# Rebalancing the first sweep: six gathered tiles per unit instead of seven, full count spans closed every seventh unit, and the schedule, index ranges and scratch placement that follow

A Trainium2 kernel in raw Bass, reviewed for correctness before it was run.

## The reference

~~~python
import numpy as np
import jax
import jax.numpy as jnp
def _softmax(x, axis=-1):
    return jax.nn.softmax(x, axis=axis)
def _gelu(x):
    return jax.nn.gelu(x, approximate=True)
def _silu(x):
    return jax.nn.silu(x)
def _sigmoid(x):
    return jax.nn.sigmoid(x)
def _layernorm(x, axis=-1, eps=1e-05):
    m = jnp.mean(x, axis=axis, keepdims=True)
    v = jnp.var(x, axis=axis, keepdims=True)
    return (x - m) / jnp.sqrt(v + eps)
def _scatter_add(tgt, idx, src, axis=0):
    return tgt.at[idx].add(src)
def _segment_sum(src, seg, n):
    return jax.ops.segment_sum(src, seg, n)
kernel_name = 'mk_gnn_resnorm_d2_gnn_r32_9cefbe'
def setup_inputs(seed: int=0):
    np.random.seed(seed)
    _w = jnp.asarray
    def _rec_inputs():
        import jax
        import jax.numpy as jnp
        _gk = jax.random.key(seed)
        x = -0.0003713 + 1 * jax.random.normal(jax.random.fold_in(_gk, 1), (3125, 128), jnp.float32)
        _s = jax.random.randint(jax.random.fold_in(_gk, 2), (50000,), 0, 3125, jnp.int32)
        _d = jax.random.randint(jax.random.fold_in(_gk, 3), (50000,), 0, 3125, jnp.int32)
        _loop = jnp.arange(3125, dtype=jnp.int32)
        src = jnp.concatenate([_s, _d, _loop])
        dst = jnp.concatenate([_d, _s, _loop])
        _o = jnp.argsort(dst, stable=True)
        src = src[_o]
        dst = dst[_o]
        edge_attr_32 = 0.000189758 + 1.00013 * jax.random.normal(jax.random.fold_in(_gk, 12), (103125, 32), jnp.float32)
        edge_attr_64 = -8.16379e-05 + 0.999858 * jax.random.normal(jax.random.fold_in(_gk, 13), (103125, 64), jnp.float32)
        edge_weight = jax.random.uniform(jax.random.fold_in(_gk, 15), (103125,), jnp.float32, 0.0, 1)
        return (x, src, dst, edge_attr_32, edge_attr_64, edge_weight)
    x, src, dst, edge_attr_32, edge_attr_64, edge_weight = _rec_inputs()
    def _L0_gnn_setup():
        import jax, jax.numpy as jnp
        import numpy as np
        N_NODES = 3125
        N_EDGES = 50000
        D_IN = 128
        D_OUT = 128
        key = jax.random.key(seed)
        k1, k2, k3 = jax.random.split(key, 3)
        x = jax.random.normal(k1, (N_NODES, D_IN), dtype=jnp.float32)
        edge_index = jax.random.randint(k2, (2, N_EDGES), 0, N_NODES, dtype=jnp.int64)
        limit = float(np.sqrt(6.0 / (D_IN + D_OUT)))
        weight = jax.random.uniform(k3, (D_IN, D_OUT), dtype=jnp.float32, minval=-limit, maxval=limit)
        bias = jnp.zeros((D_OUT,), dtype=jnp.float32)
        return {'x': x, 'edge_index': edge_index, 'weight': weight, 'bias': bias}
    _L0_gnn_all = _L0_gnn_setup()
    _L0_gnn_in = {k: v for k, v in _L0_gnn_all.items() if k in ('weight', 'bias')}
    del _L0_gnn_all
    def _L1_gnn_setup():
        import jax, jax.numpy as jnp
        import numpy as np
        N_NODES = 3125
        N_EDGES = 50000
        D = 128
        H = 8
        HD = D // H
        RAD_IN, SPH_IN, HID = (64, 32, 256)
        AVG_NUM_NEIGHBORS = 16.0
        def _mlp(x, w0, b0, w1, b1):
            return jax.nn.silu(x @ w0 + b0) @ w1 + b1
        key = jax.random.key(seed)
        ks = jax.random.split(key, 16)
        def glorot(k, shape):
            fan_in, fan_out = (shape[0], shape[1])
            s = jnp.sqrt(2.0 / (fan_in + fan_out))
            return jax.random.normal(k, shape, dtype=jnp.float32) * s
        return {'node_feats': jax.random.normal(ks[0], (N_NODES, D), dtype=jnp.float32), 'edge_feats': jax.random.normal(ks[1], (N_EDGES, RAD_IN), dtype=jnp.float32), 'chi_scalar': jax.random.normal(ks[2], (N_EDGES, SPH_IN), dtype=jnp.float32), 'cutoffs': jax.random.uniform(ks[3], (N_EDGES,), dtype=jnp.float32), 'senders': jax.random.randint(ks[4], (N_EDGES,), 0, N_NODES, dtype=jnp.int32), 'receivers': jax.random.randint(ks[5], (N_EDGES,), 0, N_NODES, dtype=jnp.int32), 'rad_w0': glorot(ks[6], (RAD_IN, HID)), 'rad_b0': jnp.zeros((HID,), jnp.float32), 'rad_w1': glorot(ks[7], (HID, D)), 'rad_b1': jnp.zeros((D,), jnp.float32), 'sph_w0': glorot(ks[8], (SPH_IN, HID)), 'sph_b0': jnp.zeros((HID,), jnp.float32), 'sph_w1': glorot(ks[9], (HID, D)), 'sph_b1': jnp.zeros((D,), jnp.float32), 'wq': glorot(ks[10], (D, D)), 'wk': glorot(ks[11], (D, D)), 'wv': glorot(ks[12], (D, D))}
    _L1_gnn_all = _L1_gnn_setup()
    _L1_gnn_in = {k: v for k, v in _L1_gnn_all.items() if k in ('rad_w0', 'rad_b0', 'rad_w1', 'rad_b1', 'sph_w0', 'sph_b0', 'sph_w1', 'sph_b1', 'wq', 'wk', 'wv')}
    del _L1_gnn_all
    return {'x': x, 'src': src, 'dst': dst, 'edge_attr_32': edge_attr_32, 'edge_attr_64': edge_attr_64, 'edge_weight': edge_weight, 'L0_gnn_weight': _L0_gnn_in['weight'], 'L0_gnn_bias': _L0_gnn_in['bias'], 'L1_gnn_rad_w0': _L1_gnn_in['rad_w0'], 'L1_gnn_rad_b0': _L1_gnn_in['rad_b0'], 'L1_gnn_rad_w1': _L1_gnn_in['rad_w1'], 'L1_gnn_rad_b1': _L1_gnn_in['rad_b1'], 'L1_gnn_sph_w0': _L1_gnn_in['sph_w0'], 'L1_gnn_sph_b0': _L1_gnn_in['sph_b0'], 'L1_gnn_sph_w1': _L1_gnn_in['sph_w1'], 'L1_gnn_sph_b1': _L1_gnn_in['sph_b1'], 'L1_gnn_wq': _L1_gnn_in['wq'], 'L1_gnn_wk': _L1_gnn_in['wk'], 'L1_gnn_wv': _L1_gnn_in['wv']}
def reference(x, src, dst, edge_attr_32, edge_attr_64, edge_weight, L0_gnn_weight, L0_gnn_bias, L1_gnn_rad_w0, L1_gnn_rad_b0, L1_gnn_rad_w1, L1_gnn_rad_b1, L1_gnn_sph_w0, L1_gnn_sph_b0, L1_gnn_sph_w1, L1_gnn_sph_b1, L1_gnn_wq, L1_gnn_wk, L1_gnn_wv):
    import jax
    import jax.numpy as jnp
    def _L0_gnn_ref(x, edge_index, weight, bias):
        import jax, jax.numpy as jnp
        import numpy as np
        N_NODES = 3125
        N_EDGES = 50000
        D_IN = 128
        D_OUT = 128
        num_nodes = x.shape[0]
        src = edge_index[0]
        dst = edge_index[1]
        deg = jax.ops.segment_sum(jnp.ones_like(src, dtype=x.dtype), src, num_segments=num_nodes)
        deg_safe = jnp.where(deg > 0, deg, jnp.ones_like(deg))
        deg_inv_sqrt = jnp.where(deg > 0, jax.lax.rsqrt(deg_safe), jnp.zeros_like(deg))
        norm = deg_inv_sqrt[src] * deg_inv_sqrt[dst]
        h = x @ weight
        msgs = norm[:, None] * h[src]
        out = jax.ops.segment_sum(msgs, dst, num_segments=num_nodes)
        return out + bias
    def _L1_gnn_ref(node_feats, edge_feats, chi_scalar, cutoffs, senders, receivers, rad_w0, rad_b0, rad_w1, rad_b1, sph_w0, sph_b0, sph_w1, sph_b1, wq, wk, wv):
        import jax, jax.numpy as jnp
        import numpy as np
        N_NODES = 3125
        N_EDGES = 50000
        D = 128
        H = 8
        HD = D // H
        RAD_IN, SPH_IN, HID = (64, 32, 256)
        AVG_NUM_NEIGHBORS = 16.0
        def _mlp(x, w0, b0, w1, b1):
            return jax.nn.silu(x @ w0 + b0) @ w1 + b1
        n_nodes = node_feats.shape[0]
        w_ij = _mlp(edge_feats, rad_w0, rad_b0, rad_w1, rad_b1)
        w_ij = w_ij + _mlp(chi_scalar, sph_w0, sph_b0, sph_w1, sph_b1)
        w_ij = w_ij.reshape(-1, H, HD)
        q = (node_feats @ wq).reshape(-1, H, HD)[receivers]
        k = (node_feats @ wk).reshape(-1, H, HD)[senders]
        alpha = (q * w_ij * k).sum(axis=-1) / jnp.sqrt(jnp.float32(HD))
        alpha = alpha * cutoffs[:, None]
        v = (node_feats @ wv).reshape(-1, H, HD)[senders]
        out = jax.ops.segment_sum(alpha[..., None] * v, receivers, num_segments=n_nodes) / AVG_NUM_NEIGHBORS
        return out.reshape(n_nodes, D)
    edge_index = jnp.stack([src, dst])
    x = _layernorm(x + _L0_gnn_ref(x, edge_index, L0_gnn_weight, L0_gnn_bias), axis=-1)
    x = _layernorm(x + _L1_gnn_ref(x, edge_attr_64, edge_attr_32, edge_weight, src, dst, L1_gnn_rad_w0, L1_gnn_rad_b0, L1_gnn_rad_w1, L1_gnn_rad_b1, L1_gnn_sph_w0, L1_gnn_sph_b0, L1_gnn_sph_w1, L1_gnn_sph_b1, L1_gnn_wq, L1_gnn_wk, L1_gnn_wv), axis=-1)
    return x
_drawn_inputs = setup_inputs
def setup_inputs(seed=0):
    import zlib
    import numpy as np
    out = dict(_drawn_inputs(seed))
    spreads = {'L0_gnn_bias': (0.0, 0.1),
     'L1_gnn_rad_b0': (0.0, 0.553),
     'L1_gnn_rad_b1': (0.0, 0.358),
     'L1_gnn_sph_b0': (0.0, 0.582),
     'L1_gnn_sph_b1': (0.0, 0.339)}
    factors = {}
    for name, (base, spread) in spreads.items():
        noise = np.random.default_rng([zlib.crc32(name.encode()), seed]).standard_normal(out[name].shape)
        drawn = base * np.exp(spread * noise) if base else spread * noise
        out[name] = jnp.asarray(drawn.astype(out[name].dtype))
    for name, factor in factors.items():
        out[name] = (out[name] * factor).astype(out[name].dtype)
    return out
~~~

## The kernel before

This version passed the check below.

Parts that the change does not touch are left out, as marked.

~~~python
from contextlib import ExitStack
import concourse.bass as bass
from concourse import mybir
P = 128
WIN = 42
PARTS = 3
DIGITS = 64
TILES = 4
GE = P * TILES
HEADS, HD = 8, 16
RAD, SPH, HID = 64, 32, 256
EPS = 1e-5
AVG_NEIGHBORS = 16.0
UNROLL = 4
FIRST, LAST = 3, 2
CHUNK = 4
LO = P
NARROW = 12
KEY0 = 128
WIDE = 112
SPANS = 3
SPAN_BATCHES = 12
CLOSE = 8
GATHERED = 7
HOTS = 6
RING1 = 4
RING2 = 8
ON_DVE = 5
F32 = mybir.dt.float32
F32R = mybir.dt.float32r
BF16 = mybir.dt.bfloat16
I32 = mybir.dt.int32
ALU = mybir.AluOpType
ACT = mybir.ActivationFunctionType
AX = mybir.AxisListType
class Step:
    def __init__(self, c, unroll=1, i=0, p=0, total=0):
        self.c, self.unroll, self.i, self.p, self.total = c, unroll, i, p, total
    @property
# ... lines 40 to 52 left out
    def round(self, k):
        per_pass = (self.total - self.slot(k) + k - 1) // k
        return self.p * per_pass + self.turn(k)
    def turn(self, k):
        return self.i * (self.unroll // k) + self.c // k
    def __mul__(self, r):
# ... lines 59 to 63 left out
class MlpSemaphores:
    def __init__(self, sem, sems, w, ring):
# ... lines 66 to 72 left out
        self.s_seed = sem(f"s_seed_{w}")
def run_steps(eng, total, step, p=0, unroll=UNROLL, last=LAST):
    turns = (total - FIRST - last) // unroll
    assert FIRST + turns * unroll + last == total and turns > 0
# ... lines 77 to 81 left out
    for c in range(total - last, total):
        step(Step(c, p=p, total=total))
def at(eng, value):
    return value if isinstance(value, int) else eng.snap(value)
def ds(start, size):
    return bass.DynSlice(start, size)
def build(nc, x, x_pad, src_idx, src_e, dst_e, dst_row, dst_first, cut_e, rad_t, sph_t, w_l0, b_l0, rad_w0, rad_b0,
          rad_w1, rad_b1, sph_w0, sph_b0, sph_w1, sph_b1, wq, wk, wv, out):
    N, D = x.shape
    NB = x_pad.shape[1]
    NP = NB * P
    G = dst_row.shape[0]
    COLS = G * TILES
    WINDOWS1, WINDOWS2 = -(-NP // NARROW), -(-NP // WIN)
    QROWS = PARTS * WIN
    PAIRS = G // 2
    UNITS = (PAIRS + 1) // 2
    COLS1 = UNITS * GATHERED + 1
    DENSE = COLS - COLS1
    COUNTED = DENSE // 2
    assert DENSE % 2 == 0 and COUNTED == 9 * (UNITS - 1) // 2
    KEYS = NB * NARROW
    LEN = 2 * SPAN_BATCHES
    PRODUCTS = -(-COUNTED // (SPANS * SPAN_BATCHES))
    assert 2 * SPANS * SPAN_BATCHES == 9 * CLOSE and PRODUCTS == (UNITS - 2) // CLOSE + 1
    OPEN = -(-(COUNTED - (PRODUCTS - 1) * SPANS * SPAN_BATCHES) // SPAN_BATCHES)
    CLEARS = (PRODUCTS - 1) * SPANS + OPEN
    MLPS2 = G - UNITS
    DEG_COLS = 18
    DEG_STEPS = -(-COLS // DEG_COLS)
    assert (DEG_STEPS - FIRST - LAST) % UNROLL == 0
    CHUNKS = -(-NB // CHUNK)
    XS_DVE = 0, NB * 3 // 10, NB * 6 // 10
    XS_ACT = NB * 6 // 10, NB * 8 // 10, NB
    HI = NP // DIGITS
    with ExitStack() as ctx:
        def sb(name, shape, dt=F32):
            return ctx.enter_context(nc.sbuf_tensor(name, shape, dt))
        def shared(name, shape, dt):
            with nc.sbuf_tensor(name, shape, dt) as tile:
                return tile
        def sem(name):
            return ctx.enter_context(nc.semaphore(name))
        def sems(name, k):
            return [sem(f"{name}{i}") for i in range(k)]
        relrow_d = nc.dram_tensor("relrow_d", (G, GE), BF16).ap()
        xs_d = nc.dram_tensor("xs_d", (NP, D), F32).ap()
        kv_d = nc.dram_tensor("kv_d", (NP, 2 * D), F32).ap()
        w_d = nc.dram_tensor("w_d", (PAIRS * P, TILES * D), F32).ap()
        q_d = nc.dram_tensor("q_d", (NP + WIN, PARTS, D), BF16).ap()
# ... lines 132 to 153 left out
        relrow = sb("relrow", [PAIRS, 2, GE], BF16)
        base_f = sb("base_f", [P, PAIRS])
        base_i = sb("base_i", [1, PAIRS], I32)
        base1_f = sb("base1_f", [P, UNITS])
        base1_i = sb("base1_i", [1, UNITS], I32)
        off = sb("off", [P, 1])
        passes_i = sb("passes_i", [1, 2], I32)
        spread = sb("spread", [P, 8])
        tile_f = sb("tile_f", [P, DENSE])
        coff = sb("coff", [P, DENSE])
        coff_i = sb("coff_i", [1, DENSE // 2], I32)
        span_f = sb("span_f", [1, PRODUCTS * SPANS])
        span_i = sb("span_i", [1, PRODUCTS * SPANS], I32)
        near = sb("near", [P, DENSE])
        hi8 = sb("hi8", [P, DENSE])
        key = sb("key", [P, DENSE])
        low_f = sb("low_f", [P, DENSE])
        iota_key = sb("iota_key", [P, KEYS], BF16)
        low_hot = sb("low_hot", [P, 2 * HOTS, LO], BF16)
# ... lines 173 to 198 left out
        dst_f = sb("dst_f", [P, COLS])
        def part(tile, at, n):
            return tile[:, at:at + n], at + n
        def part_bf(tile, at, n):
            return tile[:, at:at + n // 2].bitcast(BF16), at + n // 2
        def part_i(tile, at, n):
            return tile[:, at:at + n].bitcast(I32), at + n
        prod, to = part(late, 0, 2 * TILES * D)
# ... lines 207 to 225 left out
        src_i, to = part_i(arena, to, COLS)
        dig_i, _ = part_i(arena, 0, 2 * COLS)
        dig_i = dig_i.rearrange("p (k e) -> p k e", k=2)
        hi_hot, to = part_bf(arena, 0, 4 * HI * DEG_COLS)
        hi_hot = hi_hot.rearrange("p (k t a) -> p k t a", k=4, t=DEG_COLS)
        lo_hot, to = part_bf(arena, 4 * TILES * D, 4 * DIGITS * DEG_COLS)
        lo_hot = lo_hot.rearrange("p (k t a) -> p k t a", k=4, t=DEG_COLS)
        digits = hid[:, :, :, :].rearrange("p a b c -> p (a b c)")
        dig, to = part_bf(digits, 0, 4 * DEG_STEPS * DEG_COLS)
        dig = dig.rearrange("p (j c k) -> p j c k", j=2, k=2)
        gath2 = arena[:, :].rearrange("p (k f) -> p k f", k=RING2)
        counts = count[:, :].rearrange("p (k h w) -> p k h w", k=SPANS, h=NB)
        q_rest = prod
        q_parts, to = part_bf(spare, 0, 4 * 3 * CHUNK * D)
        xs_lo = rounded[:, 4 * TILES * D:4 * TILES * D + NB * D].rearrange("p (b f) -> p b f", b=NB)
        q_parts = q_parts.rearrange("p (k b t f) -> p k b t f", k=4, b=CHUNK, t=PARTS)
        kv_out = arena[:, 0:4 * CHUNK * 2 * D].rearrange("p (c b f) -> p c b f", c=4, b=CHUNK)
        def by_block(rows, n):
            return rows[:, 0:n * D].rearrange("p (b f) -> p b f", f=D)
        def blocks(c):
            return range(CHUNK * c, min(NB, CHUNK * (c + 1)))
        bank = [ctx.enter_context(nc.psum_tensor(f"bank{i}", [P, 512], F32)) for i in range(8)]
# ... lines 248 to 345 left out
        WEIGHTS = 16 * 19
# ... lines 347 to 349 left out
        def passes(eng, sweep):
            return eng.value_load(passes_i[0:1, sweep - 1:sweep], min_val=1, max_val=(WINDOWS1, WINDOWS2)[sweep - 1])
        def steps1(step, p):
            for c in range(UNITS):
                step(Step(c, p=p, total=UNITS))
        def steps2(step, p):
            for c in range(UNITS):
                step(Step(c, p=p, total=UNITS))
        def tiles1(s):
            return GATHERED + (1 if s.is_last() else 0)
        def gathered1(s, j):
            return (s.turn(RING1) + 1) * 16 * (TILES - j) + (16 if j and s.is_last() else 0)
        def batches(s):
            if s.is_last():
                return []
            return [Step(9 * (s.c // 2) + 4 * (s.c % 2) + j, 9 * s.unroll // 2, s.i, s.p, COUNTED)
                    for j in range(4 + s.c % 2)]
        def span_of(b):
            return Step(b.c // SPAN_BATCHES, b.unroll // SPAN_BATCHES, b.i, b.p, PRODUCTS * SPANS)
        def product(s):
            if s.is_last():
                return Step(PRODUCTS - 1, p=s.p, total=PRODUCTS)
            if s.c and s.c % CLOSE == 0:
                return Step(s.c // CLOSE - 1, s.unroll // CLOSE, s.i, s.p, PRODUCTS)
            return None
        def groups2(s):
            return [s.sub(4, j, G) for j in range(4) if not s.is_last() or j < 2]
        def pairs2(s):
            return [s.sub(2, j, PAIRS) for j in range(2) if not s.is_last() or j < 1]
        def mlps2(s):
            return [s.sub(3, j, MLPS2) for j in range(3) if not s.is_last() or j < 1]
        @block.sync
        def _(sp):
# ... lines 383 to 406 left out
            def load_features(m, mlp, group):
                edge, k = at(sp, group.n * GE), m.slot(mlp.ring)
                if not m.before(mlp.ring):
                    sp.wait_ge(mlp.s_lo, (m - mlp.ring).tick + 1)
                sp.dma_start(xraw[:, k, 0, :], rad_t[:, ds(edge, GE)]).then_inc(mlp.s_x[k], 16)
                for j in range(2):
                    sp.dma_start(xraw[j * SPH:(j + 1) * SPH, k, 1, :], sph_t[:, ds(edge, GE)]).then_inc(mlp.s_x[k], 16)
            def load_idx(pair, s_idx, s_gath, ring):
                first = at(sp, pair.n * 2)
# ... lines 416 to 569 left out
            if N % P:
                sp.dma_start(out[N // P * P:N, :], nodes[0:N % P, N // P, :]).then_inc(s_out, 16)
            sp.wait_ge(s_out, 16 * (-(-(N // P) // CHUNK) + (1 if N % P else 0)))
        @block.gpsimd
        def _(pool):
# ... lines 575 to 589 left out
            done = [0]
            def step(ins):
                done[0] += 1
                ins.then_inc(s_set, 1)
# ... lines 594 to 596 left out
            pool.wait_ge(s_cast, CAST.dst)
            far, far1 = check[:, 0:COLS], check[:, COLS:COLS + COLS1]
            mid_row, mid_row1, mid_tile = rel[:, 0:PAIRS], rel[:, PAIRS:PAIRS + UNITS], key[:, :]
            step(pool.tensor_scalar(mid_row, base_f[:, :], (WIN - 1) / 2, None, ALU.add))
            v = step(pool.tensor_scalar(mid_row1, base1_f[:, :], (WIN - 1) / 2, None, ALU.add))
            step_wait(v)
            step(pool.tensor_tensor(far.rearrange("p (g t) -> p g t", t=2 * TILES),
                                    dst_f[:, :].rearrange("p (g t) -> p g t", t=2 * TILES),
                                    mid_row.unsqueeze(2).to_broadcast([P, PAIRS, 2 * TILES]), ALU.subtract))
            most = UNITS * GATHERED
            step(pool.tensor_tensor(far1[:, 0:most].rearrange("p (g t) -> p g t", t=GATHERED),
                                    dst_f[:, 0:most].rearrange("p (g t) -> p g t", t=GATHERED),
                                    mid_row1.unsqueeze(2).to_broadcast([P, UNITS, GATHERED]), ALU.subtract))
            v = step(pool.tensor_tensor(far1[:, most:COLS1], dst_f[:, most:COLS1], mid_row1[:, UNITS - 1:UNITS],
                                        ALU.subtract))
            assert v == SET.rel, v
            pool.wait_ge(s_cast, CAST.tile)
            v = step(pool.tensor_scalar(mid_tile, tile_f[:, :], (NARROW - 1) / 2, None, ALU.add))
            step_wait(v)
            v = step(pool.tensor_tensor(near[:, :], dst_f[:, COLS1:COLS], mid_tile, ALU.subtract))
            assert v == SET.near, v
            whole = DENSE // LEN
            rest = whole * LEN
            def spans(t):
                return t[:, 0:rest].rearrange("p (k t) -> p k t", t=LEN)
            step(pool.tensor_tensor(spans(coff), spans(tile_f), spans(tile_f)[:, :, 0:1].to_broadcast([P, whole, LEN]),
                                    ALU.subtract))
            v = step(pool.tensor_tensor(coff[:, rest:DENSE], tile_f[:, rest:DENSE],
                                        tile_f[:, rest:rest + 1].to_broadcast([P, DENSE - rest]), ALU.subtract))
            step_wait(v)
            v = step(pool.tensor_scalar(check[:, COLS + COLS1:2 * COLS], coff[:, :], (WIDE - NARROW) / 2, None, ALU.subtract))
            assert v == SET.coff, v
            step(pool.tensor_copy(span_f[0:1, 0:whole], spans(tile_f)[0:1, :, 0]))
            v = step(pool.tensor_copy(span_f[0:1, whole:PRODUCTS * SPANS],
                                      tile_f[0:1, rest:rest + 1].to_broadcast([1, PRODUCTS * SPANS - whole])))
            assert v == SET.spans, v
            pool.wait_ge(s_whi, 1)
            v = step(pool.tensor_tensor(w0_lo[:, :, :], w0_raw[:, :, :], w0_hi[:, :, :].bitcast(F32), ALU.subtract))
            step_wait(v)
            for j in (1, 3):
                own = slice(j * SPH, (j + 1) * SPH)
                v = step(pool.tensor_tensor(w0_hi[own, 1, :], w0_raw[own, 1, :], w0_hi[own, 1, :].bitcast(F32), ALU.subtract))
            assert v == SET.w0, v
            step_wait(v)
# ... lines 641 to 646 left out
            pool.wait_ge(s_xs, 64)
            def gather(pair, j, s_idx, s_gath, gath, table, width):
                k = pair.sub(2, j, 2 * pair.total).slot(len(s_gath))
                pool.sem_inc(s_go, 1)
# ... lines 651 to 654 left out
            def sweep1(s):
                pool.wait_ge(s_idx1[s.slot(4)], s.round(4) * 16 + 16)
                if not s.before(RING1):
                    pool.wait_ge(s_sum1, (s - RING1).tick + 1)
                if s.c == RING1 - 1:
                    pool.wait_ge(s_pass1, s.p * PASS1 + PASS1)
                pool.sem_inc(s_go, 1)
                for t in range(tiles1(s)):
                    pool.indirect_dma_start(gath1[s.slot(RING1)][:, t * D:(t + 1) * D], None, xs_d,
                                            bass.IndirectOffsetOnAxis(ap=idx[:, s.slot(4), t:t + 1], axis=0)
                                            ).then_inc(s_gath1[2 * s.slot(RING1) + t // TILES], 16)
            def sweep2(s):
                for pair in pairs2(s):
# ... lines 668 to 671 left out
                            pool.wait_ge(s_msg, (group - RING2).tick + 1)
                        gather(pair, j, s_idx2, s_gath2, gath2, kv_d, 2 * D)
            def start_over(s_gath, done, s_again):
                pool.sem_inc(s_go, 1)
                pool.inc_swdge_sem(s_gath, done, mode="sub")
                pool.sem_inc(s_again, 1)
            with pool.Fori(0, n_pass1) as p:
                steps1(sweep1, p)
                pool.wait_ge(s_acc1, p * UNITS + UNITS)
                start_over(s_gath1, [16 * (TILES - j) * len(range(b, UNITS, RING1)) + (16 if j and b == (UNITS - 1) % RING1 else 0)
                                     for b in range(RING1) for j in range(2)], s_again[0])
            for c in range(CHUNKS):
                own = nodes[:, blocks(c)[0]:blocks(c)[-1] + 1, :]
                pool.tensor_tensor(own, own, b_l0_sb[:, :].unsqueeze(1).to_broadcast([P, len(blocks(c)), D]),
                                   ALU.add).then_inc(s_biased, 1)
            n_pass2 = passes(pool, 2)
            for j in range(4):
                pool.wait_ge(s_kvt[j], 16 * chunks_in(j, 4))
            with pool.Fori(0, n_pass2) as p:
# ... lines 691 to 694 left out
        def _(act):
            act.wait_ge(s_pre, PRE.digits)
            act.activation(dig[:, 1, 0:COLS, :], dig_i[:, 1, :].unsqueeze(2).to_broadcast([P, COLS, 2]),
                           ACT.Copy).then_inc(s_dig, 1)
            act.wait_ge(s_dst, 48)
            act.activation(base_f[:, :], base_bi[:, :], ACT.Copy).then_inc(s_cast, 1)
            act.activation(base1_f[:, :], tile_i[:, 0:UNITS * GATHERED].rearrange("p (k t) -> p k t", t=GATHERED)[:, :, 0],
                           ACT.Copy).then_inc(s_cast, 1)
            act.activation(dst_f[:, :], dst_ei[:, :], ACT.Copy).then_inc(s_cast, 1)
            act.activation(tile_f[:, :].rearrange("p (k t) -> p k t", t=2),
                           tile_i[:, COLS1:COLS].rearrange("p (k t) -> p k t", t=2)[:, :, 0:1].to_broadcast([P, COUNTED, 2]),
# ... lines 706 to 711 left out
            act.wait_ge(s_const, 6)
            act.activation(count[:, :], ones[:, 0:1].to_broadcast([P, SPANS * NB * WIDE]), ACT.Copy, scale=0.0).then_inc(s_fill, 1)
            act.activation(acc[:, :], ones[:, 0:1].to_broadcast([P, NP + WIDE]), ACT.Copy, scale=0.0).then_inc(s_fill, 1)
            act.wait_ge(s_pre, PRE.deg)
            act.activation(dinv[:, :], dinv[:, :], ACT.Sqrt).then_inc(s_degp, 1)
# ... lines 717 to 739 left out
            def seed_bias(w_ps, mlp):
                act.activation(w_ps.rearrange("p (t f) -> p t f", t=TILES),
                               b1_full[:, :].unsqueeze(1).to_broadcast([P, TILES, D]), ACT.Copy).then_inc(mlp.s_seed, 1)
            def split_hi(s, mlp):
                k = s.slot(mlp.ring)
# ... lines 745 to 767 left out
            def sweep1(s):
                activate(s, mlp1)
                if not s.is_last(2):
                    clear_counts(s)
                act.wait_ge(mlp1.s_w, s.tick + 1)
                if not s.before(2):
                    act.wait_ge(s_wstore[s.slot(2)], ((s - 2).round(2) + 1) * 16)
                act.activation(w_sb[:, s.slot(2), :], w1_ps[0][:, :], ACT.Copy).then_inc(s_wcopy, 1)
                if not s.is_last():
                    act.wait_ge(s_wcopy, s.tick + 1)
                    seed_bias(w1_ps[0][:, :], mlp1)
                if s.is_last(2):
                    clear_counts(s)
            def clear_counts(s):
                for c in range(s.c - SPANS, s.c + 1):
                    k = product(Step(c, p=s.p, total=UNITS)) if c > 0 else None
                    for j in range(OPEN if k and k.is_last() else SPANS if k else 0):
                        if min(c + j, max(c, UNITS - 2)) != s.c:
                            continue
                        act.wait_ge(s_span, k.tick + 1)
                        act.activation(counts[:, j, :, :], counts[:, j, :, :].bitcast(F32), ACT.Copy, scale=0.0).then_inc(s_zero, 1)
            with act.Fori(0, n_pass1) as p:
                steps1(sweep1, p)
                for j in range(2):
                    act.wait_ge(s_wstore[j], (p + 1) * 16 * ((UNITS + 1 - j) // 2))
                act.wait_ge(s_acc1, p * UNITS + UNITS)
            def root(c, s_var, s_std):
                act.wait_ge(s_var, c + 1)
# ... lines 796 to 807 left out
            def q_hi(c):
                n = len(blocks(c))
                act.wait_ge(s_projq, c + 1)
                if c >= 4:
                    act.wait_ge(s_qt[c % 4], 16 * (c // 4) + (16 if c % 4 == 1 else 0))
                act.activation(q_parts[:, c % 4, 0:n, 0, :], by_block(bank[4 + c % 2], n), ACT.Copy).then_inc(s_hi, 1)
            def q_mid(c):
# ... lines 815 to 870 left out
        def _(pe):
# ... lines 872 to 926 left out
            def sum1(s):
                b, rows = s.slot(2), gath1[s.slot(RING1)]
                pe.wait_ge(s_hot1, s.tick + 1)
                if not s.before(1):
                    pe.wait_ge(s_acc1, s.tick)
                if product(s) and not s.is_last():
                    pe.wait_ge(s_wide, (product(s).tick + 1) * SPANS)
                for j in range(2):
                    pe.wait_ge(s_gath1[2 * s.slot(RING1) + j], gathered1(s, j))
                    for t in range(j * TILES, min(j * TILES + TILES, tiles1(s))):
                        mm = add_tile(rows[:, t * D:(t + 1) * D], b, t, tiles1(s))
                mm.then_inc(s_sum1, 1)
            def count_batch(batch):
                pe.wait_ge(s_batch, batch.tick + 1)
                if not batch.before(2):
# ... lines 942 to 946 left out
                mm.then_inc(s_count, 1)
            def sum_spans(added, p):
                pe.wait_ge(s_add, added)
                pe.wait_ge(s_split, p + 1)
# ... lines 951 to 955 left out
            def sweep1(s):
# ... lines 957 to 959 left out
                    layer1(s + 1, mlp1)
                    layer2(s, mlp1, w1_ps[0])
                    count_batch(own[0])
                    count_batch(own[1])
                    sum1(s)
                    for batch in own[2:]:
                        count_batch(batch)
                    return
                if s.is_last():
                    layer2(s, mlp1, w1_ps[0], range(2))
                    sum1(s)
                    layer2(s, mlp1, w1_ps[0], range(2, 4))
                    pe.wait_ge(s_acc1, s.tick + 1)
                    pe.wait_ge(s_zero, s.p * CLEARS + CLEARS - OPEN)
                    sum_spans((s.p + 1) * COUNTED, s.p)
                    return
                layer1(s + 1, mlp1)
                count_batch(own[0])
                if product(s):
                    pe.wait_ge(s_acc1, s.tick)
                    sum_spans(own[0].tick, s.p)
                count_batch(own[1])
                layer2(s, mlp1, w1_ps[0], range(2))
                sum1(s)
                for batch in own[2:3]:
                    count_batch(batch)
                layer2(s, mlp1, w1_ps[0], range(2, 4))
                for batch in own[3:]:
                    count_batch(batch)
            with pe.Fori(0, n_pass1) as p:
                steps1(sweep1, p)
                pe.wait_ge(s_acc1, p * UNITS + UNITS)
                pe.wait_ge(s_again[0], p + 1)
                pe.wait_ge(s_wide, (p * PRODUCTS + PRODUCTS) * SPANS)
                pe.wait_ge(s_wcopy, p * UNITS + UNITS)
            def convolve(c):
# ... lines 996 to 1110 left out
        def _(dve):
# ... lines 1112 to 1170 left out
            pre(dve.tensor_reduce(small[:, 1:2], near[:, :], AX.X, ALU.max, apply_absolute_value=True))
            dve.wait_ge(s_set, SET.coff)
            v = pre(dve.tensor_reduce(small[:, 6:7], check[:, COLS + COLS1:2 * COLS], AX.X, ALU.max, apply_absolute_value=True))
            pre_wait(v)
# ... lines 1175 to 1192 left out
            assert v == PRE.passes, v
            dve.wait_ge(s_set, SET.spans)
            dve.wait_ge(s_cast, CAST.rows)
            v1 = pre(dve.tensor_scalar(base1_f[:, :], base1_f[:, :], small[:, 3:4], None, ALU.mult))
            pre(dve.tensor_scalar(span_f[:, :], span_f[:, :], small[0:1, 3:4], None, ALU.mult))
            pre(dve.tensor_scalar(coff_i[:, :], coff[0:1, :].rearrange("p (k t) -> p k t", t=2)[:, :, 0], small[0:1, 3:4], None, ALU.mult))
            pre(dve.tensor_scalar(small[:, 5:6], small[:, 3:4], float(WIN - NARROW), float(NARROW), ALU.mult, ALU.add))
            v_t = pre(dve.tensor_scalar(tile_f[:, :], tile_f[:, :], small[:, 3:4], None, ALU.mult))
            pre_wait(v1)
            most = UNITS * GATHERED
            pre(dve.tensor_tensor(rel1[:, 0:most].rearrange("p (g t) -> p g t", t=GATHERED),
                                  dst_f[:, 0:most].rearrange("p (g t) -> p g t", t=GATHERED),
                                  base1_f[:, :].unsqueeze(2).to_broadcast([P, UNITS, GATHERED]), ALU.subtract))
            pre(dve.tensor_tensor(rel1[:, most:COLS1], dst_f[:, most:COLS1], base1_f[:, UNITS - 1:UNITS], ALU.subtract))
            pre_wait(v_t)
            pre(dve.tensor_tensor(near[:, :], dst_f[:, COLS1:COLS], tile_f[:, :], ALU.subtract))
            dve.memset(minus[:, :], -1.0).then_inc(s_minus, 1)
            v = pre(dve.memset(off[:, :], 0.0))
            pre_wait(v)
            n_pass1 = passes(dve, 1)
            def start_pass1(p):
                own = slice(0, COLS1)
                dve.tensor_scalar(base1_i[:, :], base1_f[0:1, :], off[0:1, 0:1], None, ALU.add).then_inc(s_pass1, 1)
                dve.tensor_scalar(span_i[:, :], span_f[:, :], off[0:1, 0:1], None, ALU.add).then_inc(s_pass1, 1)
                dve.tensor_scalar(rel[:, own], rel1[:, :], off[:, 0:1], None, ALU.subtract).then_inc(s_pass1, 1)
                dve.tensor_scalar(key[:, :], near[:, :], off[:, 0:1], float(KEY0), ALU.subtract, ALU.subtract).then_inc(s_pass1, 1)
                dve.wait_ge(s_pass1, p * PASS1 + 4)
                dve.tensor_scalar(check[:, own], rel[:, own], small[:, 5:6], 1024.0, ALU.is_ge, ALU.mult).then_inc(s_pass1, 1)
                dve.tensor_scalar(check[:, COLS:COLS + DENSE], key[:, :], float(NARROW - KEY0), 1024.0, ALU.is_ge, ALU.mult).then_inc(s_pass1, 1)
                dve.tensor_scalar(check[:, COLS + DENSE:COLS + 2 * DENSE], key[:, :], float(-KEY0), -1024.0, ALU.is_lt,
                                  ALU.mult).then_inc(s_pass1, 1)
# ... lines 1224 to 1226 left out
                dve.tensor_tensor(rel[:, own], rel[:, own], check[:, own], ALU.add).then_inc(s_pass1, 1)
                dve.tensor_tensor(key[:, :], key[:, :], check[:, COLS:COLS + DENSE], ALU.add).then_inc(s_pass1, 1)
                dve.wait_ge(s_pass1, p * PASS1 + 11)
                dve.tensor_tensor(key[:, :], key[:, :], check[:, COLS + DENSE:COLS + 2 * DENSE], ALU.add).then_inc(s_pass1, 1)
                dve.wait_ge(s_pass1, p * PASS1 + PASS1)
            def next_rows():
                dve.tensor_scalar(relrow[:, :, :], relrow0[:, :, :], off[0:PAIRS, 0:1], float(PARTS),
                                  ALU.subtract, ALU.mult).then_inc(s_rows, 1)
            def start_pass2(p):
                dve.tensor_scalar(base_i[:, :], base_f[0:1, :], off[0:1, 0:1], None, ALU.add).then_inc(s_pass2, 1)
                dve.tensor_scalar(rel[:, :], rel0[:, :], off[:, 0:1], None, ALU.subtract).then_inc(s_pass2, 1)
                dve.wait_ge(s_pass2, p * PASS2 + 2)
                dve.tensor_scalar(off[:, :], off[:, :], float(WIN), None, ALU.add).then_inc(s_pass2, 1)
                dve.wait_ge(s_pass2, p * PASS2 + PASS2)
            def one_hot(s, first=2 * TILES, n=2 * TILES):
                at = rel[:, ds(s.n * first, n)].unsqueeze(2).to_broadcast([P, n, WIN])
                nodes_in = iota_win[:, :].unsqueeze(1).to_broadcast([P, n, WIN])
                return dve.tensor_tensor(onehot[:, s.slot(2), 0:n, :], at, nodes_in, ALU.is_equal)
            def split_lo(s, mlp):
                dve.wait_ge(mlp.s_hi, s.tick + 1)
                k, b = s.slot(mlp.ring), s.slot(2)
                for m in range(2):
                    for t in range(TILES):
                        own = slice(t * P, (t + 1) * P)
                        last = dve.tensor_tensor(xsplit[RAD:P, b, m, own], xraw[:, k, m, own],
                                                 xsplit[0:RAD, b, m, own].bitcast(F32), ALU.subtract)
                last.then_inc(mlp.s_lo, 1)
            def load(row, first, n, most):
                _, values = nc.values_load_multi_w_load_instructions(
                    row[0:1, ds(first, n)], engines=[mybir.EngineType.DVE], min_val=0, max_val=most,
                    skip_runtime_bounds_check_because="the rows hold node numbers and offsets checked against the width")
                return values
            def add_window(base, width, ps, s_sum, value, s_acc, tick):
                dve.wait_ge(s_sum, value)
                here = acc[:, ds(base, width)]
# ... lines 1262 to 1273 left out
            def add_counts(batch, offset):
# ... lines 1275 to 1278 left out
                if batch.c % SPAN_BATCHES == 0 and not span.before(SPANS):
                    dve.wait_ge(s_zero, span.p * CLEARS + span.c - SPANS + 1)
                here = counts[:, span.slot(SPANS), :, ds(offset, NARROW)]
                dve.tensor_tensor(here, here.bitcast(F32), count_ps[batch.slot(2)][:, 0:KEYS].rearrange("p (h w) -> p h w", h=NB),
                                  ALU.add).then_inc(s_add, 1)
            def low_xs(s):
# ... lines 1285 to 1292 left out
                if s.c == 3:
                    last.then_inc(s_split, 1)
                    dve.wait_ge(s_split, s.p + 1)
                    dve.memset(minus[:, :], 0.0).then_inc(s_minus, 1)
            def rows_of_sweep2(p):
                dve.tensor_scalar(base_f[:, :], base_f[:, :], small[:, 3:4], None, ALU.mult).then_inc(s_early, 1)
                dve.tensor_scalar(small[0:PAIRS, 4:5], relrow0[:, 0, 0:1], small[0:PAIRS, 3:4], None, ALU.mult).then_inc(s_early, 1)
                dve.wait_ge(s_early, p * EARLY + 2)
                dve.tensor_tensor(by_pair(rel0[:, :]), by_pair(dst_f[:, :]), pair_bcast(base_f[:, :]), ALU.subtract).then_inc(s_early, 1)
                dve.tensor_scalar(relrow0[:, :, :], relrow0[:, :, :], small[0:PAIRS, 4:5], None, ALU.subtract).then_inc(s_early, 1)
                dve.wait_ge(s_early, p * EARLY + 4)
                dve.tensor_scalar(relrow[:, :, :], relrow0[:, :, :], float(PARTS), None, ALU.mult).then_inc(s_early, 1)
                dve.wait_ge(s_early, p * EARLY + 5)
            def sweep1(s):
                own = batches(s)
                if s.is_last():
                    bases = load(base1_i, s.n, 1, NP - 1)
                    span_bases = load(span_i, (product(s) * SPANS).n, SPANS, NP - 1)
                    dve.wait_ge(s_acc1, s.tick)
                    add_window(bases[0], WIN, sum1_ps, s_sum1, s.tick + 1, s_acc1, s.tick)
                    rows_of_sweep2(s.p)
                    dve.wait_ge(s_acc1, s.tick + 1)
                    add_spans(product(s), span_bases)
                    return
                if s.before(1):
                    one_hot(s, GATHERED, tiles1(s)).then_inc(s_hot1, 1)
                    for j in range(HOTS):
                        hots(own[0] + j)
                bases = load(base1_i, s.n, 1, NP - 1)
                offsets = []
                def next_offset():
                    if len(offsets) < len(own):
                        offsets.extend(load(coff_i, own[len(offsets)].n, 1, WIDE - NARROW))
                def batch(j):
                    if j < len(own):
                        add_counts(own[j], offsets[j])
                        more_hots(own[j])
                        next_offset()
                next_offset()
                if product(s):
                    span_bases = load(span_i, (product(s) * SPANS).n, SPANS, NP - 1)
                    if own:
                        more_hots(own[0])
                        if not s.is_last(2):
                            split_lo(s + 2, mlp1)
                        dve.wait_ge(s_sum1, s.tick)
                        one_hot(s + 1, GATHERED, tiles1(s + 1)).then_inc(s_hot1, 1)
                    dve.wait_ge(s_acc1, s.tick)
                    add_spans(product(s), span_bases)
                    if own:
                        add_counts(own[0], offsets[0])
                        next_offset()
                    batch(1)
                else:
                    batch(0)
                    batch(1)
# ... lines 1349 to 1351 left out
                if not product(s):
                    if not s.before(1):
                        dve.wait_ge(s_sum1, s.tick)
                    one_hot(s + 1, GATHERED, tiles1(s + 1)).then_inc(s_hot1, 1)
                if not s.before(1):
                    dve.wait_ge(s_acc1, s.tick)
                if product(s):
                    dve.wait_ge(s_wide, (product(s).tick + 1) * SPANS)
                add_window(bases[0], WIN, sum1_ps, s_sum1, s.tick + 1, s_acc1, s.tick)
                for j in range(3, len(own)):
                    batch(j)
                if 1 <= s.c <= 3:
                    low_xs(s)
            def add_spans(k, bases):
                for j in range(SPANS):
                    if j:
                        dve.wait_ge(s_wide, k.tick * SPANS + j)
                    add_window(bases[j], WIDE, span_ps[:, j * WIDE:(j + 1) * WIDE], s_span, k.tick + 1, s_wide, k.tick)
            dve.wait_ge(s_fill, 3)
            dve.wait_ge(s_cast, CAST.all)
            with dve.Fori(0, n_pass1) as p:
# ... lines 1373 to 1376 left out
                steps1(sweep1, p)
                dve.wait_ge(s_wide, (p * PRODUCTS + PRODUCTS) * SPANS)
                dve.wait_ge(s_zero, p * CLEARS + CLEARS)
            dve.memset(off[:, :], 0.0).then_inc(s_rows, 1)
            dve.wait_ge(s_rows, 1)
# ... lines 1382 to 1607 left out
EARLY = 5
class PRE:
    digits = 1
    deg = 9
    dinv = 11
    xs = 12
    viol = 19
    half = 21
    passes = 24
class SET:
    rel = 5
    near = 7
    coff = 10
    spans = 12
    w0 = 15
class CAST:
    dst = 3
    tile = 4
    rows = 5
    all = 7
def _pad(a, n, fill):
    import numpy as np
    out = np.full((n,) + a.shape[1:], fill, a.dtype)
    out[:a.shape[0]] = a
    return out
def kernel(**inputs):
# ... lines 1634 to 1663 left out
    args = {k: nc.dram_tensor(f"in_{k}", v.shape, mybir.dt.from_np(v.dtype), kind="ExternalInput").ap()
            for k, v in arrays.items()}
    args["out"] = nc.dram_tensor("out_0", a["x"].shape, F32, kind="ExternalOutput").ap()
# ... lines 1667 to 1670 left out
~~~

## The change

The change moves edge columns from the gathered path to the count-matrix path, so that each of the 51 units issues six indirect gathers (four in the last unit) instead of seven or eight. The 504 dense columns become 252 batches, which fill 7 products of 3 spans by 12 batches exactly. The last product then closes at unit 49 rather than after the final window, which shortens the end of the sweep. `coff` moves into an idle part of `hid`, the sweep-2 row preparation moves ahead of the last window add, and the first MLP's low-part split uses wider instructions.

~~~diff
--- before.py
+++ after.py
@@ -19,10 +19,11 @@
 KEY0 = 128
 WIDE = 112
 SPANS = 3
 SPAN_BATCHES = 12
-CLOSE = 8
-GATHERED = 7
+CLOSE = 7
+GATHERED = 6
+SHORT = 2
 HOTS = 6
 RING1 = 4
 RING2 = 8
 ON_DVE = 5
@@ -95,16 +96,16 @@
     WINDOWS1, WINDOWS2 = -(-NP // NARROW), -(-NP // WIN)
     QROWS = PARTS * WIN
     PAIRS = G // 2
     UNITS = (PAIRS + 1) // 2
-    COLS1 = UNITS * GATHERED + 1
+    COLS1 = UNITS * GATHERED - SHORT
     DENSE = COLS - COLS1
     COUNTED = DENSE // 2
-    assert DENSE % 2 == 0 and COUNTED == 9 * (UNITS - 1) // 2
     KEYS = NB * NARROW
     LEN = 2 * SPAN_BATCHES
     PRODUCTS = -(-COUNTED // (SPANS * SPAN_BATCHES))
-    assert 2 * SPANS * SPAN_BATCHES == 9 * CLOSE and PRODUCTS == (UNITS - 2) // CLOSE + 1
+    assert COUNTED == PRODUCTS * SPANS * SPAN_BATCHES and PRODUCTS * CLOSE == UNITS - 2
+    assert SPANS * SPAN_BATCHES == 5 * CLOSE + 1
     OPEN = -(-(COUNTED - (PRODUCTS - 1) * SPANS * SPAN_BATCHES) // SPAN_BATCHES)
     CLEARS = (PRODUCTS - 1) * SPANS + OPEN
     MLPS2 = G - UNITS
     DEG_COLS = 18
@@ -159,9 +160,8 @@
         off = sb("off", [P, 1])
         passes_i = sb("passes_i", [1, 2], I32)
         spread = sb("spread", [P, 8])
         tile_f = sb("tile_f", [P, DENSE])
-        coff = sb("coff", [P, DENSE])
         coff_i = sb("coff_i", [1, DENSE // 2], I32)
         span_f = sb("span_f", [1, PRODUCTS * SPANS])
         span_i = sb("span_i", [1, PRODUCTS * SPANS], I32)
         near = sb("near", [P, DENSE])
@@ -231,8 +231,9 @@
         lo_hot, to = part_bf(arena, 4 * TILES * D, 4 * DIGITS * DEG_COLS)
         lo_hot = lo_hot.rearrange("p (k t a) -> p k t a", k=4, t=DEG_COLS)
         digits = hid[:, :, :, :].rearrange("p a b c -> p (a b c)")
         dig, to = part_bf(digits, 0, 4 * DEG_STEPS * DEG_COLS)
+        coff, _ = part(digits, 4 * GE, DENSE)
         dig = dig.rearrange("p (j c k) -> p j c k", j=2, k=2)
         gath2 = arena[:, :].rearrange("p (k f) -> p k f", k=RING2)
         counts = count[:, :].rearrange("p (k h w) -> p k h w", k=SPANS, h=NB)
         q_rest = prod
@@ -355,23 +356,22 @@
         def steps2(step, p):
             for c in range(UNITS):
                 step(Step(c, p=p, total=UNITS))
         def tiles1(s):
-            return GATHERED + (1 if s.is_last() else 0)
+            return GATHERED - (SHORT if s.is_last() else 0)
         def gathered1(s, j):
-            return (s.turn(RING1) + 1) * 16 * (TILES - j) + (16 if j and s.is_last() else 0)
+            return (s.turn(RING1) + 1) * 16 * (TILES - 2 * j) - (16 * SHORT if j and s.is_last() else 0)
         def batches(s):
-            if s.is_last():
+            if s.is_last(2):
                 return []
-            return [Step(9 * (s.c // 2) + 4 * (s.c % 2) + j, 9 * s.unroll // 2, s.i, s.p, COUNTED)
-                    for j in range(4 + s.c % 2)]
+            turn, at = divmod(s.c, CLOSE)
+            return [Step(SPANS * SPAN_BATCHES * turn + 5 * at + j, p=s.p, total=COUNTED)
+                    for j in range(6 if at == CLOSE - 1 else 5)]
         def span_of(b):
             return Step(b.c // SPAN_BATCHES, b.unroll // SPAN_BATCHES, b.i, b.p, PRODUCTS * SPANS)
         def product(s):
-            if s.is_last():
-                return Step(PRODUCTS - 1, p=s.p, total=PRODUCTS)
             if s.c and s.c % CLOSE == 0:
-                return Step(s.c // CLOSE - 1, s.unroll // CLOSE, s.i, s.p, PRODUCTS)
+                return Step(s.c // CLOSE - 1, p=s.p, total=PRODUCTS)
             return None
         def groups2(s):
             return [s.sub(4, j, G) for j in range(4) if not s.is_last() or j < 2]
         def pairs2(s):
@@ -602,14 +602,14 @@
             step_wait(v)
             step(pool.tensor_tensor(far.rearrange("p (g t) -> p g t", t=2 * TILES),
                                     dst_f[:, :].rearrange("p (g t) -> p g t", t=2 * TILES),
                                     mid_row.unsqueeze(2).to_broadcast([P, PAIRS, 2 * TILES]), ALU.subtract))
-            most = UNITS * GATHERED
+            most = (UNITS - 1) * GATHERED
             step(pool.tensor_tensor(far1[:, 0:most].rearrange("p (g t) -> p g t", t=GATHERED),
                                     dst_f[:, 0:most].rearrange("p (g t) -> p g t", t=GATHERED),
-                                    mid_row1.unsqueeze(2).to_broadcast([P, UNITS, GATHERED]), ALU.subtract))
-            v = step(pool.tensor_tensor(far1[:, most:COLS1], dst_f[:, most:COLS1], mid_row1[:, UNITS - 1:UNITS],
-                                        ALU.subtract))
+                                    mid_row1[:, 0:UNITS - 1].unsqueeze(2).to_broadcast([P, UNITS - 1, GATHERED]), ALU.subtract))
+            v = step(pool.tensor_tensor(far1[:, most:COLS1], dst_f[:, most:COLS1],
+                                        mid_row1[:, UNITS - 1:UNITS].to_broadcast([P, COLS1 - most]), ALU.subtract))
             assert v == SET.rel, v
             pool.wait_ge(s_cast, CAST.tile)
             v = step(pool.tensor_scalar(mid_tile, tile_f[:, :], (NARROW - 1) / 2, None, ALU.add))
             step_wait(v)
@@ -618,18 +618,14 @@
             whole = DENSE // LEN
             rest = whole * LEN
             def spans(t):
                 return t[:, 0:rest].rearrange("p (k t) -> p k t", t=LEN)
-            step(pool.tensor_tensor(spans(coff), spans(tile_f), spans(tile_f)[:, :, 0:1].to_broadcast([P, whole, LEN]),
-                                    ALU.subtract))
-            v = step(pool.tensor_tensor(coff[:, rest:DENSE], tile_f[:, rest:DENSE],
-                                        tile_f[:, rest:rest + 1].to_broadcast([P, DENSE - rest]), ALU.subtract))
+            v = step(pool.tensor_tensor(spans(coff), spans(tile_f), spans(tile_f)[:, :, 0:1].to_broadcast([P, whole, LEN]),
+                                        ALU.subtract))
             step_wait(v)
             v = step(pool.tensor_scalar(check[:, COLS + COLS1:2 * COLS], coff[:, :], (WIDE - NARROW) / 2, None, ALU.subtract))
             assert v == SET.coff, v
-            step(pool.tensor_copy(span_f[0:1, 0:whole], spans(tile_f)[0:1, :, 0]))
-            v = step(pool.tensor_copy(span_f[0:1, whole:PRODUCTS * SPANS],
-                                      tile_f[0:1, rest:rest + 1].to_broadcast([1, PRODUCTS * SPANS - whole])))
+            v = step(pool.tensor_copy(span_f[0:1, 0:whole], spans(tile_f)[0:1, :, 0]))
             assert v == SET.spans, v
             pool.wait_ge(s_whi, 1)
             v = step(pool.tensor_tensor(w0_lo[:, :, :], w0_raw[:, :, :], w0_hi[:, :, :].bitcast(F32), ALU.subtract))
             step_wait(v)
@@ -677,9 +673,9 @@
                 pool.sem_inc(s_again, 1)
             with pool.Fori(0, n_pass1) as p:
                 steps1(sweep1, p)
                 pool.wait_ge(s_acc1, p * UNITS + UNITS)
-                start_over(s_gath1, [16 * (TILES - j) * len(range(b, UNITS, RING1)) + (16 if j and b == (UNITS - 1) % RING1 else 0)
+                start_over(s_gath1, [16 * (TILES - 2 * j) * len(range(b, UNITS, RING1)) - (16 * SHORT if j and b == (UNITS - 1) % RING1 else 0)
                                      for b in range(RING1) for j in range(2)], s_again[0])
             for c in range(CHUNKS):
                 own = nodes[:, blocks(c)[0]:blocks(c)[-1] + 1, :]
                 pool.tensor_tensor(own, own, b_l0_sb[:, :].unsqueeze(1).to_broadcast([P, len(blocks(c)), D]),
@@ -780,10 +776,10 @@
                     clear_counts(s)
             def clear_counts(s):
                 for c in range(s.c - SPANS, s.c + 1):
                     k = product(Step(c, p=s.p, total=UNITS)) if c > 0 else None
-                    for j in range(OPEN if k and k.is_last() else SPANS if k else 0):
-                        if min(c + j, max(c, UNITS - 2)) != s.c:
+                    for j in range(SPANS if k else 0):
+                        if (c + (0, 0, 1)[j] if k.is_last() else c + j) != s.c:
                             continue
                         act.wait_ge(s_span, k.tick + 1)
                         act.activation(counts[:, j, :, :], counts[:, j, :, :].bitcast(F32), ACT.Copy, scale=0.0).then_inc(s_zero, 1)
             with act.Fori(0, n_pass1) as p:
@@ -965,21 +961,19 @@
                     for batch in own[2:]:
                         count_batch(batch)
                     return
                 if s.is_last():
-                    layer2(s, mlp1, w1_ps[0], range(2))
+                    layer2(s, mlp1, w1_ps[0])
                     sum1(s)
-                    layer2(s, mlp1, w1_ps[0], range(2, 4))
-                    pe.wait_ge(s_acc1, s.tick + 1)
-                    pe.wait_ge(s_zero, s.p * CLEARS + CLEARS - OPEN)
-                    sum_spans((s.p + 1) * COUNTED, s.p)
                     return
                 layer1(s + 1, mlp1)
-                count_batch(own[0])
+                for batch in own[0:1]:
+                    count_batch(batch)
                 if product(s):
                     pe.wait_ge(s_acc1, s.tick)
-                    sum_spans(own[0].tick, s.p)
-                count_batch(own[1])
+                    sum_spans(s.p * COUNTED + (product(s).c + 1) * SPANS * SPAN_BATCHES, s.p)
+                for batch in own[1:2]:
+                    count_batch(batch)
                 layer2(s, mlp1, w1_ps[0], range(2))
                 sum1(s)
                 for batch in own[2:3]:
                     count_batch(batch)
@@ -1198,13 +1192,14 @@
             pre(dve.tensor_scalar(coff_i[:, :], coff[0:1, :].rearrange("p (k t) -> p k t", t=2)[:, :, 0], small[0:1, 3:4], None, ALU.mult))
             pre(dve.tensor_scalar(small[:, 5:6], small[:, 3:4], float(WIN - NARROW), float(NARROW), ALU.mult, ALU.add))
             v_t = pre(dve.tensor_scalar(tile_f[:, :], tile_f[:, :], small[:, 3:4], None, ALU.mult))
             pre_wait(v1)
-            most = UNITS * GATHERED
+            most = (UNITS - 1) * GATHERED
             pre(dve.tensor_tensor(rel1[:, 0:most].rearrange("p (g t) -> p g t", t=GATHERED),
                                   dst_f[:, 0:most].rearrange("p (g t) -> p g t", t=GATHERED),
-                                  base1_f[:, :].unsqueeze(2).to_broadcast([P, UNITS, GATHERED]), ALU.subtract))
-            pre(dve.tensor_tensor(rel1[:, most:COLS1], dst_f[:, most:COLS1], base1_f[:, UNITS - 1:UNITS], ALU.subtract))
+                                  base1_f[:, 0:UNITS - 1].unsqueeze(2).to_broadcast([P, UNITS - 1, GATHERED]), ALU.subtract))
+            pre(dve.tensor_tensor(rel1[:, most:COLS1], dst_f[:, most:COLS1],
+                                  base1_f[:, UNITS - 1:UNITS].to_broadcast([P, COLS1 - most]), ALU.subtract))
             pre_wait(v_t)
             pre(dve.tensor_tensor(near[:, :], dst_f[:, COLS1:COLS], tile_f[:, :], ALU.subtract))
             dve.memset(minus[:, :], -1.0).then_inc(s_minus, 1)
             v = pre(dve.memset(off[:, :], 0.0))
@@ -1245,10 +1240,11 @@
             def split_lo(s, mlp):
                 dve.wait_ge(mlp.s_hi, s.tick + 1)
                 k, b = s.slot(mlp.ring), s.slot(2)
                 for m in range(2):
-                    for t in range(TILES):
-                        own = slice(t * P, (t + 1) * P)
+                    width = GE // 2 if mlp is mlp1 else P
+                    for t in range(GE // width):
+                        own = slice(t * width, (t + 1) * width)
                         last = dve.tensor_tensor(xsplit[RAD:P, b, m, own], xraw[:, k, m, own],
                                                  xsplit[0:RAD, b, m, own].bitcast(F32), ALU.subtract)
                 last.then_inc(mlp.s_lo, 1)
             def load(row, first, n, most):
@@ -1306,14 +1302,11 @@
             def sweep1(s):
                 own = batches(s)
                 if s.is_last():
                     bases = load(base1_i, s.n, 1, NP - 1)
-                    span_bases = load(span_i, (product(s) * SPANS).n, SPANS, NP - 1)
+                    rows_of_sweep2(s.p)
                     dve.wait_ge(s_acc1, s.tick)
                     add_window(bases[0], WIN, sum1_ps, s_sum1, s.tick + 1, s_acc1, s.tick)
-                    rows_of_sweep2(s.p)
-                    dve.wait_ge(s_acc1, s.tick + 1)
-                    add_spans(product(s), span_bases)
                     return
                 if s.before(1):
                     one_hot(s, GATHERED, tiles1(s)).then_inc(s_hot1, 1)
                     for j in range(HOTS):
@@ -1332,12 +1325,11 @@
                 if product(s):
                     span_bases = load(span_i, (product(s) * SPANS).n, SPANS, NP - 1)
                     if own:
                         more_hots(own[0])
-                        if not s.is_last(2):
-                            split_lo(s + 2, mlp1)
-                        dve.wait_ge(s_sum1, s.tick)
-                        one_hot(s + 1, GATHERED, tiles1(s + 1)).then_inc(s_hot1, 1)
+                        split_lo(s + 2, mlp1)
+                    dve.wait_ge(s_sum1, s.tick)
+                    one_hot(s + 1, GATHERED, tiles1(s + 1)).then_inc(s_hot1, 1)
                     dve.wait_ge(s_acc1, s.tick)
                     add_spans(product(s), span_bases)
                     if own:
                         add_counts(own[0], offsets[0])
@@ -1616,11 +1608,11 @@
     passes = 24
 class SET:
     rel = 5
     near = 7
-    coff = 10
-    spans = 12
-    w0 = 15
+    coff = 9
+    spans = 10
+    w0 = 13
 class CAST:
     dst = 3
     tile = 4
     rows = 5
~~~

## The check

The check is the build for the chip, then a run in the instruction-level simulator with its race detector on. The run must end, and the outputs must be finite and agree with the reference within bounds. The ways it can end:

A. it passes
B. a data race: two accesses to the same memory (SBUF, PSUM or DRAM) that nothing orders, a PSUM bank conflict among them
C. a semaphore race: a wait that different increments can meet, or an increment or clear that is not ordered with a wait and can change what the wait sees
D. deadlock or hang: instructions wait on each other for ever, whether the build finds the cycle, the simulator stops, or the run times out
E. NaN or inf turns up in an output or on the way
F. wrong values: finite, but they differ from the reference by more than the check allows
G. a read of memory that was never written or still holds another tile's data, or an access out of bounds
H. the build refuses the kernel: no space, an operand or instruction that the hardware rules do not allow, or a check of the builder such as low-precision accumulation
I. the chip stops the program with an error

## The review, before the run

Sizes first. With 103125 edges, G = 202, COLS = 808, PAIRS = 101, UNITS = 51. `COLS1` = 306 − 2 = 304, DENSE = 504, COUNTED = 252, PRODUCTS = 7. All three asserts hold: 252 = 7·36, 7·7 = 49 and 36 = 5·7 + 1. `batches` yields 49·5 + 7 = 252 batches, numbered without gaps. Units 49 and 50 have none.

Gather semaphores are safe. A full unit puts 4 tiles on semaphore j=0 and 2 on j=1. Unit 50 puts 4 on j=0 and none on j=1. For unit 50 (slot 2, turn 12), `gathered1` gives 13·64 and 13·32 − 32 = 384, and 12 earlier units deliver 384. `start_over` subtracts the same amounts. In `sum1` the j=1 tile range of unit 50 is empty, so `mm` still names the last real matmul.

Column ranges are safe. `most` = 300, the tail 300:304 broadcasts one base, and one-hot unit 50 reads 4 columns from 300. COLS1 stays even, so the dense pairs line up.

`s_set` counts: rel 5, near 7, coff 9, spans 10, w0 13. These match the new `SET`. `whole` = 21 fills `span_f` and `span_i` exactly, so dropping the remainder instructions leaves no unwritten column.

Products close at units 7, 14, …, 49. `sum_spans` waits for `s.p * COUNTED + (product(s).c + 1) * 36` adds, and DVE makes exactly those before that unit's `add_spans`. At unit 7 PE counts batch 36 first, so `more_hots(own[0])` can proceed. DVE adds batch 36 only after `add_spans`, so there is no cycle.

Clears are safe. Ordinary products clear slots at c, c+1 and c+2. The last product clears two at 49 and one at 50. That makes 21, equal to CLEARS. Span 4 starts at batch 48 in unit 9 and its clear is in unit 8. Span 5 starts at batch 60 in unit 11 and its clear is in unit 9. PE no longer waits on `s_zero`, but the first add of each span from span 3 on does, and PE waits on `s_add`.

Unit 49 has an empty `own`. PE slices `own[0:1]` and `own[1:2]`, and DVE guards `own` or uses `batch(j)`. `split_lo(51)` is not reached in the product branch. The one-hot for unit 50 is now built unconditionally, so `s_hot1` reaches 51. PE runs `sum_spans` before `layer2(49)`, so ACT's `s_w` wait precedes a satisfied `s_span` wait. `sum1(49)` waits for `s_wide` 21, which needs only PE's spans and DVE.

PSUM: `sum_spans` waits for `s_acc1` and `sum1` waits for `s_wide`, so neither overwrites a window still being read. The unit-50 sum waits for `s_acc1` 50.

`coff` in `hid`: `dig` ends at word 1620 and `coff` covers 2048 to 2552, so they do not overlap. The last read of `coff` is the `coff_i` instruction, and `pre_wait(v)` on the later memset covers it. DVE's visible `split_lo` calls for mlp1 come after that, and ACT fills `hid` only after PE has consumed the split. The dtype of `hid` is not shown. If it were F32R, the unbitcast reads of `coff` could be refused. The unsplit second layer and the F32 treatment elsewhere suggest F32.

`split_lo` with width 256 covers the same 512 columns in two instructions.

Data: six tiles span about 23 nodes against 42. A pair spans about 8 against 12. A span's last offset is about 85 against 100. The one-pass case should still hold.

Least trust goes to `rows_of_sweep2(s.p)`, now ahead of the last window add. Before, `s_early` also implied that the final `sum1` was done. If `rel0`, or a buffer filled after `s_early`, shared memory with `onehot` or `gath1`, that would be a race. Nothing shown says so: `relrow` has its own tensor, and `rel0` must survive sweep 2, whose gathers cover all of `arena`. Next is `check`, which must now hold COLS + 2·DENSE = 1816 words; its allocation is not shown.

Chances: A 75%, B 8%, C 1%, D 4%, E 1%, F 4%, G 2%, H 5%, I 0%.

Forecast: A

## The result

The version failed with a semaphore race.

~~~text
SemaphoreRace: Pool (I-6043) decrements semaphore 142:s_gath1_5 from 384 to 0 and is not ordered after PE (I-21715)'s wait for it >= 384, which this update can make false again: on hardware the wait may pass before that, after it, or never.
~~~

## The repair

A later version passed the same check. Against the failing version:

~~~diff
--- before.py
+++ after.py
@@ -921,19 +921,19 @@
                 return pe.matmul(bank[7][:, 0:3 * WIN], rows, onehot[:, b, k:k + 3, :].rearrange("p t n -> p (t n)"),
                                  start=(k == 0), stop=(k == n - 1), skip_group_check=True)
             def sum1(s):
                 b, rows = s.slot(2), gath1[s.slot(RING1)]
                 pe.wait_ge(s_hot1, s.tick + 1)
                 if not s.before(1):
                     pe.wait_ge(s_acc1, s.tick)
                 if product(s) and not s.is_last():
                     pe.wait_ge(s_wide, (product(s).tick + 1) * SPANS)
-                for j in range(2):
+                for j in range(2 if tiles1(s) > TILES else 1):
                     pe.wait_ge(s_gath1[2 * s.slot(RING1) + j], gathered1(s, j))
                     for t in range(j * TILES, min(j * TILES + TILES, tiles1(s))):
                         mm = add_tile(rows[:, t * D:(t + 1) * D], b, t, tiles1(s))
                 mm.then_inc(s_sum1, 1)
             def count_batch(batch):
                 pe.wait_ge(s_batch, batch.tick + 1)
                 if not batch.before(2):
                     pe.wait_ge(s_add, (batch - 2).tick + 1)
                 at_tile = 2 * batch.slot(HOTS)
~~~

## Why

**The lines.** `SHORT = 2` with `GATHERED = 6` gives the last unit `tiles1(s)` = 6 − 2 = 4 tiles, exactly `TILES`. `sum1` still ran `for j in range(2)`. For unit 50 the j=1 turn therefore emits `pe.wait_ge(s_gath1[2 * s.slot(RING1) + j], gathered1(s, j))`, and the tile range after it, from 4 to min(8, 4), is empty. No matmul follows that wait inside `sum1`.

**Which semaphore.** `steps1` makes steps with the default unroll, so unit 50 has slot 50 mod 4 = 2 and turn 12. Its j=1 semaphore is number 2·2 + 1 = 5. `gathered1` gives 13·16·2 − 32 = 384. In `start_over`, b=2 and j=1 give 32·13 − 32 = 384. Both numbers match the message: a wait for `>= 384` and a decrement "from 384 to 0".

**Why nothing orders them.** `mm.then_inc(s_sum1, 1)` stands after the loop in the source, but it attaches to the matmul held in `mm`. For unit 50 that is the last tile of j=0. PE's order is therefore: wait on j=0, four matmuls (the last carries the `s_sum1` increment), then the wait on semaphore 5.

The last matmul releases DVE's `add_window`, which waits on `s_sum1` and is handed `s_acc1` to advance. Pool waits with `pool.wait_ge(s_acc1, p * UNITS + UNITS)` and then runs `start_over`. That chain leaves PE before the wait on semaphore 5. Pool waits for nothing PE does after it, so the decrement may come first.

Before the change the last unit had 8 tiles. The j=1 wait stood ahead of four matmuls and `mm` was one of them, so the same chain passed through the wait.

Unit 46 also waits on semaphore 5 for 384: turn 11, and 12·32 = 384. It cannot be the unordered one, because two matmuls follow its wait and unit 46's `s_sum1` increment comes after that wait. The message names no loop trip; this argument and the repair single out unit 50.

The counts themselves are right. The twelve earlier units on that slot deliver 12·32 = 384, so the value is already there when Pool reaches the decrement.

**The repair.** Its one line, `for j in range(2 if tiles1(s) > TILES else 1):`, drops the j=1 turn when no tile uses it. Only unit 50 is affected, since every other unit has 6 tiles. This is a cure.

The dropped wait guarded no data, because all four tiles of unit 50 signal the j=0 semaphore, whose wait stays ahead of the matmuls. All 384 increments of semaphore 5 are still awaited, by unit 46, and that wait reaches Pool's decrement through `s_sum1` and `s_acc1`.

The repair changes nothing else and the later version passed. The regrouped products, the clears, `coff` in `hid`, the wider `split_lo` and the moved `rows_of_sweep2` therefore had no part in the failure.

**Not settled.** The evidence does not show how many first-sweep passes the run took.

## On a chip

Possibly, though the window is narrow: if PE reached the wait only after Pool's subtraction, it would see 0 and stall for ever, since in a single pass nothing raises that semaphore again, and in a further pass Pool would soon stop behind the stalled PE. PE normally has only that one wait to evaluate while the matmul, the DVE add and Pool's wake-up must all come first. This rests on the code and on the Trainium skill's page on the big picture, which says the engines run separate instruction streams and meet only through semaphores; no chip run is shown.

## The review in hindsight

The review reached the faulty spot and read it for the wrong property: "In `sum1` the j=1 tile range of unit 50 is empty, so `mm` still names the last real matmul." The sentence is true. It settles that `mm` exists, and the paragraph ends there. What went unchecked is that the wait is still emitted when the range is empty, and that it now stands after `mm` in PE's stream.

The lines before it compare amounts: "12 earlier units deliver 384" and "`start_over` subtracts the same amounts." Equal totals show that the wait can be met. They were taken to show that the subtraction comes after the wait. "Gather semaphores are safe" was concluded from totals alone, and C got 1%.

Starting from `start_over` and walking backwards would have shown it. Pool waits for `s_acc1`, DVE raises that after `s_sum1`, and `s_sum1` rides on `mm`. The question is then whether each PE wait on `s_gath1` precedes the `mm` of its unit. For unit 50 and j=1 it does not. All of these lines were printed except the part of `add_window` that raises `s_acc1`, and its call names that semaphore.

The doubts went instead to `rows_of_sweep2`, the size of `check` and the dtype of `hid`, none of which the repair had to touch.

## What to carry to other kernels

When a change shortens the last trip of a loop that waits and then works, look for a wait whose work has become empty. It guards no work of that trip, and it may fall after the instruction whose increment tells other engines that the trip is done. Where a semaphore is subtracted or cleared for reuse, matching totals are not enough: trace from the clear back to every wait on it by another engine and require that an increment issued after that wait leads to the clear.
